# A change to a kernel

A Trainium2 kernel in raw Bass. Each change is traced through the code before it is run; then its result is given, and at the end why.

## The inputs

From the reference program:

~~~python
kernel_name = 'mk_adaln_ffn_d1_seqx_r4_1af548'
~~~

The reference program's inputs, by name, type and shape:

~~~text
x: float32 [64, 64, 256]
cond_1024: float32 [64, 256]
L0_cond_gate_w: float32 [768, 4]
L0_cond_gate_b: float32 [4]
L0_cond_time_w: float32 [256, 8]
L0_cond_time_b: float32 [8]
L0_cond_ew1: float32 [4, 256, 1024]
L0_cond_eb1: float32 [4, 1024]
L0_cond_ew2: float32 [4, 1024, 256]
L0_cond_eb2: float32 [4, 256]
L0_cond_sw1: float32 [256, 1024]
L0_cond_sb1: float32 [1024]
L0_cond_sw2: float32 [1024, 256]
L0_cond_sb2: float32 [256]
L0_ffn_index_b: int32 [512]
L0_ffn_index_t: int32 [512]
L0_ffn_sw1: float32 [128, 256]
L0_ffn_sb1: float32 [128]
L0_ffn_sw2: float32 [128, 256]
L0_ffn_sb2: float32 [128]
L0_ffn_sw3: float32 [256, 128]
L0_ffn_sb3: float32 [256]
L0_ffn_s_ln_g: float32 [128]
L0_ffn_s_ln_b: float32 [128]
L0_ffn_sg_w: float32 [1, 256]
L0_ffn_sg_b: float32 [1]
L0_ffn_eg_w: float32 [8, 256]
L0_ffn_eg_b: float32 [8]
L0_ffn_exp_bias: float32 [8]
L0_ffn_ew1: float32 [8, 128, 256]
L0_ffn_eb1: float32 [8, 128]
L0_ffn_ew2: float32 [8, 128, 256]
L0_ffn_eb2: float32 [8, 128]
L0_ffn_ew3: float32 [8, 256, 128]
L0_ffn_eb3: float32 [8, 256]
L0_ffn_sel_ln_g: float32 [128]
L0_ffn_sel_ln_b: float32 [128]
~~~

## The kernel

This version passes the check below. Parts that the changes do not touch are left out, as marked.

~~~python
from contextlib import ExitStack, contextmanager
import concourse.bass as bass
from concourse import mybir
F32 = mybir.dt.float32
F16 = mybir.dt.float16
I32 = mybir.dt.int32
ACT = mybir.ActivationFunctionType
ALU = mybir.AluOpType
AX = mybir.AxisListType
P = 128
NB, NT, D = 64, 64, 256
TOK = NB * NT
H = 1024
E, SH = 4, 4
DB, HB = D // P, H // P
HEAD = NT // 3
HP = HEAD + (NT - 2 * HEAD)
WS = 1024.0
CH = 256
NS = TOK // CH
SEG = NT - 2 * HEAD
BS = 3 * SEG
CB = CH // NT
SLOTS = 11
RC = SLOTS * SEG
KEPT = (3, 2, 2, 3)
KEPT0 = (0, 0, 1, 0)
NR = (2 * 3 * NB + E * (SLOTS - 1)) // SLOTS
NRMIN = -(-2 * 2 * NB // SLOTS)
NSLOT = NR * SLOTS
ROW = SLOTS + 1
# ... lines 32 to 44 stand in the diff
FC = 512
NQ = TOK // FC
NH = 2 * NQ
@contextmanager
def by_two(eng, start, end):
    with eng.Fori(0, (end - start) // 2) as i:
        yield i * 2 + start
def program(nc, a):
    with ExitStack() as ctx:
        def sb(name, shape, dt=F32):
            return ctx.enter_context(nc.sbuf_tensor(name, shape, dt))
# ... lines 56 to 62 stand in the diff
        xs = sb("xs", [P, 2, 2 * DB, CH], F16)
        ytmp = sb("ytmp", [P, 2, DB, CH])
        ident = sb("ident", [P, P])
        onesm = sb("onesm", [P, P])
        tri = sb("tri", [P, P])
        stage = sb("stage", [P, 2, 1024])
        F0 = sb("F0", [P, 1024], F16)
        V0 = sb("V0", [P, 2, D], F16)
        w3e = sb("w3e", [P, FE, D])
        b1 = sb("b1", [P, (E + 1) * HB])
        b2 = sb("b2", [P, (E + 1) * DB])
# ... lines 74 to 79 stand in the diff
        fb1 = sb("fb1", [P, NJ])
        fb2 = sb("fb2", [P, NJ])
        gam = sb("gam", [P, 2])
        bet = sb("bet", [P, 2])
        gid = sb("gid", [P, MGX], I32)
        sid = sb("sid", [P, MGX], I32)
        f4 = sb("f4", [P, 16, MG])
        kint = sb("kint", [P, 2, MG], I32)
        gams = sb("gams", [P, 2])
# ... lines 89 to 96 stand in the diff
        gsum = lent[:, 0:6 * NB].rearrange("p (d r b) -> p d r b", d=DB, r=3)
        gin = lent[:, 6 * NB:12 * NB].rearrange("p (k b) -> p k b", b=NB)
        cond = lent[:, 12 * NB:14 * NB].rearrange("p (d b) -> p d b", d=DB)
        silc = lent[:, 14 * NB:16 * NB].rearrange("p (d b) -> p d b", d=DB)
        prep = stage[:, :, :].rearrange("p a b -> p (a b)")
        iot = prep[:, 0:MX]
        kdiag = prep[:, MX:MX + M].rearrange("p (g t) -> p g t", g=MG)
        kcmp = prep[:, MX + M:MX + 2 * M]
        oh16 = prep[:, MX:MX + MG * MX // 2].bitcast(F16).rearrange("p (g s) -> p g s", g=MG)
        f5 = prep[:, 1920:1920 + 3 * MGX].rearrange("p (n g) -> p n g", g=MGX)
        gcol = prep[:, 1936:1936 + MGX].bitcast(I32)
        slate = acc[:, :, NS1 * CB * BS:NB * BS]
        trow = acc[0:1, 0, 14 * CB * BS:14 * CB * BS + NSLOT]
        G = lease[0:NB, 0:28 * E].rearrange("p (n e) -> p n e", e=E)
        gcnt = lease[0:NB, 28 * E:28 * E + E * NCNT].rearrange("p (e n) -> p e n", n=NCNT)
        gw = lease[:, 208:208 + 3 * DB * E].rearrange("p (k e) -> p k e", e=E)
        tw = lease[:, 232:232 + 2 * DB * E].rearrange("p (k e) -> p k e", e=2 * E)
        c0b = lease[:, :]
        f0w = F0[:, :].bitcast(F32)
# ... lines 116 to 128 stand in the diff
        psy2 = ctx.enter_context(nc.psum_tensor("ps_out", [P, 2, 512], F32))
        psy = [psy2[:, j, :] for j in range(2)]
        psg = ctx.enter_context(nc.psum_tensor("ps_small", [P, 512], F32))
        pst = ctx.enter_context(nc.psum_tensor("ps_turn", [P, 512], F32))
        zeros = hbuf[:, 0, 0, 0:2, :].rearrange("p h c -> p (h c)")
        def w1(e, part, db, hb):
            return W[:, bass.ds(e * WE + (part * 2048 + db * 1024 + hb * P), P)]
        def w2(e, part, hb, db):
            return W[:, bass.ds(e * WE + (4096 + part * 2048 + hb * D + db * P), P)]
        def fw(part, which, db):
            at = (part * 2 + which) * 2 * P + db * P
            return F0[:, at:at + P]
# ... lines 141 to 171 left out
        ce_mm, ce_made, ce8_out, gcol_out = sem("ce_mm"), sem("ce_made"), sem("ce8_out"), sem("gcol_out")
        c0_mm, c0_ready = sem("c0_mm"), sem("c0_ready")
        xc_in = [sem(f"xc_in{q}") for q in range(2)]
        xc_out = [sem(f"xc_out{q}") for q in range(2)]
        xc_made = sem("xc_made")
        dv = sem("dv")
        cond_exp = sem("cond_exp")
        gate_in = sem("gate_in")
        gate_mm = sem("gate_mm")
        gate_log = sem("gate_log")
# ... lines 182 to 187 stand in the diff
        sums_done = sem("sums_done")
        pool_step = sem("pool_step")
        block = ctx.enter_context(nc.Block())
        R0 = NS1
        def half_x(f):
            b, t = slice(f * CB, (f + 1) * CB), slice(f * CH, (f + 1) * CH)
            return (a["xT"][:, :, t], x32[:, :, t], x32[:, :, t].rearrange("p d (b t) -> p d b t", t=NT),
                    xtok[:, 0:DB, b, :], xtok[:, DB:2 * DB, b, :], 1.0)
        def quarter_w1(c):
            h = slice(c * 2 * P, (c + 1) * 2 * P)
            v = [t.rearrange("p (k h) -> p k h", k=DB)[:, :, h]
                 for t in (ws32[:, 0:2048], W[:, SH * WE:SH * WE + 2048], W[:, SH * WE + 2048:SH * WE + 4096])]
            return (a["sw1"].rearrange("(k p) h -> p k h", p=P)[:, :, h], v[0], *v, WS)
        def half_w2(c):
            at = SH * WE + 4096 + c * 1024
            src = ws32[:, 2048 + c * 1024:3072 + c * 1024]
            return (a["sw2"][c * 512:(c + 1) * 512, :].rearrange("(k p) d -> p k d", p=P),
                    src.rearrange("p (k d) -> p k d", d=D), src, W[:, at:at + 1024], W[:, at + 2048:at + 3072], WS)
        opening = [half_x(0)] + [quarter_w1(c) for c in range(4)] + [half_x(1), half_w2(0), half_w2(1)]
        def piece_src(n):
            if n < 4 * E:
# ... lines 209 to 213 left out
        def piece_size(n):
            return 512 if n == 4 * E else 1024
        NPIECE = 4 * E + 1
        def expert_loops(eng, start, step):
            for r in range(start, NRMIN):
                step(r, r % 2)
                if r == NRMIN - 4:
                    count = chunk_count(eng)
                    parity = eng.value_load(tab[0:1, NR * ROW + 1:NR * ROW + 2], min_val=0, max_val=1)
                    other = eng.value_load(tab[0:1, NR * ROW + 3:NR * ROW + 4], min_val=0, max_val=1)
# ... lines 224 to 230 left out
        def x_piece(q):
            b = slice(q * 8, (q + 1) * 8)
            return (x32[:, :, q * 512:(q + 1) * 512].rearrange("p d (b t) -> p d b t", t=NT),
                    xtok[:, 0:DB, b, :], xtok[:, DB:2 * DB, b, :])
        def chunk_count(eng):
            return eng.value_load(tab[0:1, NR * ROW:NR * ROW + 1], min_val=NRMIN - 2, max_val=NR - 2) + 2
        SW = W32[:, 0:E * WE // 2]
        def take(base, lo, shape, dt=F32):
# ... lines 239 to 241 left out
            words = n if dt is not F16 else n // 2
# ... lines 243 to 251 left out
        CR, GR = 3, 6
        chl = take(SW, 0, [CR, 2 * DB, FC], F16)
        ghl = take(SW, 3072, [GR, 2, FC], F16)
# ... lines 255 to 265 left out
        xw = X[:, :, :].bitcast(F32)
        moe, moe2, xg = yw[:, 0:D], yw[:, D:2 * D], yw[:, 2 * D:3 * D]
        ce8 = yw[0:FE, 3 * D:4 * D]
        stf = stage[:, :, :].rearrange("p a b -> p (a b)")
        ctab = stf[0:1, 0:MX].bitcast(I32)
# ... lines 271 to 289 left out
        Cm = take(stf, 1280, [P], F16)
# ... lines 291 to 310 left out
        PARTS = ((0, 4), (4, 4), (8, 1))
        MAGIC = float(0x5f3759df)
# ... lines 313 to 318 left out
        def last_bank(j):
            bank = (ps1[3][:, :], ps1[2][:, :], psy[0], pst[:, :], psg[:, :])[j // 2]
            return bank[:, j % 2 * D:(j % 2 + 1) * D]
        def row_bank(k, n):
            pair = (ps1[0], ps1[1]) if k in (5, 7) else (pst, psg)
            return pair[n // 2][:, n % 2 * D:(n % 2 + 1) * D]
        def fwg(j, which, db):
            at = ((j * 2 + which) * DB + db) * P
            return fwr[:, at:at + P]
        def summed(k):
            return atok[:, :, k * (FC // NT):(k + 1) * (FC // NT), :]
        def halves(k, part):
            return chl[:, k % CR, part * DB:(part + 1) * DB, :].rearrange("p d (b t) -> p d b t", t=NT)
        def column(at):
            return acc[:, :, bass.ds(at, 1)]
        def groups_of(eng, body):
            eng.wait_ge(rows_ready, 1)
            groups = eng.value_load(tab[0:1, NR * ROW + 2:NR * ROW + 3], min_val=1, max_val=MGX)
# ... lines 337 to 387 left out
        def stage2_act(act):
# ... lines 389 to 423 left out
            def gcentre(g, n):
# ... lines 425 to 429 left out
                cols = slice(PARTS[n][0] * P, (PARTS[n][0] + PARTS[n][1]) * P)
                nc.scalar.activation(sqg[:, cols], centre_bank(n), ACT.Square).then_inc(gsq_ready, 1)
# ... lines 432 to 473 left out
        def stage2_pe(pe, output_late):
            pe.wait_ge(const2_ready, 1)
            def first(k):
                pe.wait_ge(c_hi, k + 1)
                for which in range(2):
# ... lines 479 to 481 left out
                    for xp, wp in ((0, 0), (0, 1), (1, 0)):
                        if which == 0 and xp == 1:
                            pe.wait_ge(c_lo, k + 1)
                        for db in range(DB):
                            mm = pe.matmul(ps1[which][:, :], fw(wp, which, db), chl[:, k % CR, 2 * xp + db, :],
                                           start=(n == 0), stop=(n == 5))
                            n += 1
                    mm.then_inc(ab_done[which], 1)
            def centre(k):
# ... lines 491 to 495 left out
                for part in range(2):
                    mm = pe.matmul(psy[0], Cm, ghl[:, k % GR, part, :], start=(part == 0), stop=(part == 1))
                mm.then_inc(c_done, 1)
            def variance(k):
# ... lines 500 to 502 left out
                for n in range(MG):
                    mm = pe.matmul(psy[1][:, k * MG + n:k * MG + n + 1], sq[:, k % 2, n * P:(n + 1) * P],
                                   onesm[:, 0:1], start=True, stop=True)
                mm.then_inc(var_mm, 1)
            def second(k):
# ... lines 508 to 513 left out
                for n in range(MG):
                    for i, (gp, vp) in enumerate(((0, 0), (0, 1), (1, 0))):
                        mm = pe.matmul(row_bank(k, n), ghl[:, k % GR, gp, n * P:(n + 1) * P], V0[:, vp, :],
                                       start=(i == 0), stop=(i == 2))
                mm.then_inc(u_done, 1)
            def router(g):
                pe.wait_ge(cg_pool, g + 1)
                for db in range(DB):
                    pe.matmul(ps1[2][:, P:P + 9], cgT[:, db, :], rwr[:, db, :],
                              start=(db == 0), stop=(db == DB - 1))
            def gfirst(g, s):
                if s >= 2:
                    pe.wait_ge(gg_made, g * 5 + (s - 1))
                for j in range(SETS[s][0], SETS[s][0] + SETS[s][1]):
                    for which in range(2):
                        for db in range(DB):
                            mm = pe.matmul(product(which, j), fwg(j, which, db), cgT[:, db, :],
                                           start=(db == 0), stop=(db == DB - 1))
                mm.then_inc(gab_done, 1)
            def turn_hot(g):
                pe.wait_ge(hot2_ready, g + 1)
                pe.wait_ge(var_taken, NQ // 2)
                pe.transpose(psy[1][0:FE, 0:P], roh, ident[:, :]).then_inc(hot_turned, 1)
# ... lines 537 to 543 left out
            def gvariance(g):
                pe.wait_ge(gsq_ready, g * 3 + 3)
                for j in range(NJ):
                    mm = pe.matmul(psy[0][:, D + j:D + j + 1], sqg[:, j * P:(j + 1) * P], onesm[:, 0:1],
                                   start=True, stop=True)
                mm.then_inc(gvar_mm, 1)
# ... lines 550 to 552 left out
            def gsecond(g):
                for j in range(NJ):
# ... lines 555 to 559 left out
                    mm = pe.matmul(last_bank(j), gcg32[:, j * P:(j + 1) * P], w, start=True, stop=True)
                    if j % 2 == 1 or j == NJ - 1:
                        mm.then_inc(gu_done, 1)
# ... lines 563 to 608 left out
        def stage2_dve(dve, link, late_store):
            def inverse_root(step, out, tm, qm):
                step(nc.vector.tensor_scalar(out.bitcast(I32), tm.bitcast(I32), -0.5, MAGIC, ALU.mult, ALU.add))
# ... lines 612 to 678 left out
            def choose(g):
# ... lines 680 to 682 left out
                glink(nc.vector.tensor_reduce(rm[:, 0:1], rsel, AX.X, ALU.max))
                glink(nc.vector.scalar_tensor_tensor(rcand, rsel, rm[:, 0:1], io8, ALU.is_equal, ALU.mult))
                glink(nc.vector.tensor_reduce(rm[:, 1:2], rcand, AX.X, ALU.min))
# ... lines 686 to 688 left out
                glink(nc.vector.tensor_reduce(rm[:, 5:6], rcand, AX.X, ALU.add))
# ... lines 690 to 711 left out
            def mixed(g):
# ... lines 713 to 717 left out
                for j in range(1, NJ):
# ... lines 719 to 721 left out
                    part = (moe, moe2)[j % 2]
                    nc.vector.scalar_tensor_tensor(part, last_bank(j), rse[:, j - 1:j], part, ALU.mult,
# ... lines 724 to 781 left out
        def stage2_pool(pool, link):
            pool.wait_ge(rows_ready, 1)
            link(nc.gpsimd.tensor_scalar(Cm32, ident[:, :], -1.0 / FH, None, ALU.add))
# ... lines 785 to 787 left out
            regs = [pool.alloc_register(f"pool_column{j}") for j in range(8)]
            groups = pool.value_load(tab[0:1, NR * ROW + 2:NR * ROW + 3], min_val=1, max_val=MGX)
            def gather(g):
                nc.gpsimd.indirect_dma_start(
                    out=xg, out_offset=None, in_=a["xR"],
                    in_offset=bass.IndirectOffsetOnAxis(ap=gid[:, g:g + 1], axis=0)).then_inc(xg_in, 16)
                for at in range(0, P, 8):
                    pool.load(regs, ctab[0:1, g * P + at:g * P + at + 8])
                    cols = [pool.snap(x, min_val=0, max_val=COLS - 1) for x in regs]
                    for j in range(8):
                        i = nc.gpsimd.tensor_copy(cgT[:, :, at + j:at + j + 1], column(cols[j]))
                i.then_inc(cg_pool, 1)
            def scatter(g):
                pool.wait_ge(moe_ready, g + 1)
                nc.gpsimd.indirect_dma_start(
                    out=a["out"], out_offset=bass.IndirectOffsetOnAxis(ap=sid[:, g:g + 1], axis=0),
                    in_=moe, in_offset=None, bounds_check=TOK - 1, oob_is_err=False).then_inc(scat_done, 16)
# ... lines 805 to 856 left out
        def _(act):
# ... lines 858 to 865 left out
            def gelus(g, e, size=CH, js=range(4)):
                first = isinstance(g, int) and g == 0
                for j in js:
# ... lines 869 to 871 left out
                    for k in range(2):
                        hb = 2 * j + k
                        i = nc.scalar.activation(
                            h32[:, j, k * size:(k + 1) * size], ps1[j][:, k * size:(k + 1) * size],
                            ACT.Gelu_apprx_tanh, bias=b1[:, bass.ds(e * HB + hb, 1)], scale=1.0 / WS)
                    i.then_inc(h32_ready, 1)
            def store(g, parity):
                act.wait_ge(y_done, g + 1)
                for db in range(DB):
                    i = nc.scalar.activation(
                        atok[:, db, bass.ds(g * CB, CB), :],
                        psy[parity][:, db * CH:(db + 1) * CH].rearrange("p (b t) -> p b t", t=NT),
                        ACT.Identity, bias=b2[:, SH * DB + db:SH * DB + db + 1], scale=1.0 / WS)
                i.then_inc(y_taken, 1)
            def high_piece(e, k):
                act.wait_ge(wr_in[k % 2], e * 32 + 16 * (k // 2 + 1))
                at = k * 1024 + (2048 if k >= 2 else 0)
                nc.scalar.activation(W[:, bass.ds(e * WE + at, 1024)], stage[:, k % 2, :], ACT.Copy,
                                     scale=WS).then_inc(hi_ready, 1)
            def high_f0():
                act.wait_ge(wr_in[0], 16 * (2 * E + 1))
# ... lines 893 to 897 left out
            gelus(0, SH)
            open_high(6, 8)
            high_x(1)
            gelus(1, SH)
            store(0, 0)
            high_x(2)
            gelus(2, SH)
# ... lines 905 to 908 left out
            def weigh(e, pieces=((), ())):
                for u in range(2):
                    gelus(e * 2 + (3 + u), SH)
# ... lines 912 to 921 left out
            for g, n in ((7, 8), (8, 11), (9, 14)):
                gelus(g, SH, js=(0, 1))
                high_piece(n // 4, n % 4)
                gelus(g, SH, js=(2, 3))
# ... lines 926 to 932 left out
            for g in range(9, NS1 - 1):
                gelus(g + 1, SH)
# ... lines 935 to 940 left out
            nc.scalar.activation(c0b, psg[:, D:2 * D], ACT.Copy).then_inc(c0_ready, 1)
            def expert_of(eng, r):
                return eng.value_load(tab[0:1, bass.ds(r * ROW + SLOTS, 1)], min_val=0, max_val=E - 1)
            def bias(r, parity):
# ... lines 945 to 948 left out
                for db in range(DB):
                    i = nc.scalar.activation(
                        ytmp[:, bass.ds(parity, 1), db, 0:RC].rearrange("p o c -> p (o c)"),
                        psy2[:, bass.ds(parity, 1), db * RC:(db + 1) * RC].rearrange("p o c -> p (o c)"),
                        ACT.Identity, bias=b2[:, bass.ds(e * DB + db, 1)], scale=1.0 / WS)
# ... lines 954 to 964 left out
            gelus(last + (R0 + 1), SH)
            bias(last, parity)
            gelus(last + (R0 + 2), SH)
            stage2_act(act)
        @block.tensor
        def _(pe):
            def hidden(g, e, rhs, size=CH):
                first = isinstance(g, int) and g == 0
                for j in range(4):
                    if not first:
                        pe.wait_ge(h32_ready, g * 4 + (j - 3))
                    else:
                        pe.wait_ge(w_split, j + 2)
                    for k in range(2):
                        hb = 2 * j + k
                        out = ps1[j][:, k * size:(k + 1) * size]
                        n = 0
                        for wp, xp in ((0, 0), (0, 1), (1, 0)):
                            for db in range(DB):
                                mm = pe.matmul(out, w1(e, wp, db, hb), rhs(xp, db),
                                               start=(n == 0), stop=(n == 5))
                                n += 1
                    mm.then_inc(l1_done, 1)
# ... lines 988 to 994 stand in the diff
                pe.wait_ge(x_staged, r + 1)
                hidden(r + R0, expert_of(r), lambda xp, db: xs[:, parity, 2 * xp + db, 0:RC], RC)
            def output(g, e, parity, size=CH):
                if not (isinstance(g, int) and g < 2):
                    pe.wait_ge(y_taken, g - 1)
                pe.wait_ge(h_ready, g * 4 + 4)
                for db in range(DB):
                    out = psy2[:, bass.ds(parity, 1), db * size:(db + 1) * size].rearrange("p o c -> p (o c)")
                    n = 0
                    for hb in range(HB):
                        for wp, hp in ((0, 0), (0, 1), (1, 0)):
                            h = hbuf[:, bass.ds(parity, 1), hp, hb, 0:size].rearrange("p o c -> p (o c)")
                            mm = pe.matmul(out, w2(e, wp, hb, db), h, start=(n == 0), stop=(n == 3 * HB - 1))
                            n += 1
                mm.then_inc(y_done, 1)
            pe.wait_ge(zeros_ready, 1)
            for n in range(WARM):
                pe.matmul(pst[:, :], zeros[:, 0:P], zeros, start=True, stop=True)
# ... lines 1013 to 1016 left out
            output(0, SH, 0)
            hidden_shared(2)
            output(1, SH, 1)
            with pe.Fori(1, 4) as q:
                hidden_shared(q * 2 + 1)
                output(q * 2, SH, 0)
                pe.wait_ge(x_split, q + 1)
                hidden_shared(q * 2 + 2)
                output(q * 2 + 1, SH, 1)
            hidden_shared(9)
            output(8, SH, 0)
            pe.wait_ge(small_in, 8 * 16)
            pe.wait_ge(gate_in, 1)
            for k in range(3 * DB):
                pe.matmul(psg[0:NB, 0:E], gin[:, k, :], gw[:, k, :], start=(k == 0), stop=(k == 3 * DB - 1))
            for k in range(DB):
                mm = pe.matmul(psg[0:NB, 8:8 + 2 * E], silc[:, k, :], tw[:, k, :], start=(k == 0), stop=(k == DB - 1))
            mm.then_inc(gate_mm, 1)
            hidden_shared(10)
            output(9, SH, 1)
            pe.wait_ge(sel_ready, 1)
# ... lines 1038 to 1046 stand in the diff
                    pe.matmul(psy[1][:, D:2 * D], mean0, vg, start=True, stop=True)
# ... lines 1048 to 1060 stand in the diff
            pe.wait_ge(ce_made, 1)
            output(11, SH, 1)
            hidden_shared(13)
            output(12, SH, 0)
            pe.wait_ge(slots_ready, 1)
            pe.matmul(psg[:, D:2 * D], betrep, w30, start=True, stop=False)
            pe.matmul(psg[:, D:2 * D], onesm[0:1, :], b3s, start=False, stop=True).then_inc(c0_mm, 1)
            pe.wait_ge(r_split, 4 * E)
            hidden_expert(0, 0)
            output(NS1 - 1, SH, 1)
            def key():
                pe.wait_ge(key_ready, 1)
                for g in range(MG):
                    mm = pe.matmul(pst[:, g * P:(g + 1) * P], onesm[:, :], kdiag[:, g, :], start=True, stop=True)
                mm.then_inc(key_mm, 1)
            def place():
# ... lines 1077 to 1079 left out
                pe.matmul(psg[:, 0:2 * MG], tri[:, :], both, start=True, stop=True)
                pe.matmul(psg[:, 2 * MG:4 * MG], onesm[:, :], both, start=True, stop=True).then_inc(place_mm, 1)
            def pack():
                pe.wait_ge(place_ready, 1)
                for j in range(MGX):
                    for g in range(MG):
                        mm = pe.matmul(psg[:, 16 + 4 * j:20 + 4 * j], oh16[:, g, j * P:(j + 1) * P], vals[:, g, :],
                                       start=(g == 0), stop=(g == MG - 1))
                mm.then_inc(pack_mm, 1)
            def step(r, parity):
                hidden_expert(r, parity)
                output(r + (R0 - 1), expert_of(r - 1), 1 - parity, RC)
                if r == 14:
                    key()
                if r == 18:
                    place()
                if r == 20:
                    pack()
# ... lines 1098 to 1105 stand in the diff
            output(last + R0, expert_of(last), parity, RC)
            hidden_late(1)
            output_late(0)
            pe.wait_ge(h32_ready, late * 4 + 6)
            stage2_pe(pe, output_late)
        @block.vector
        def _(dve):
            steps = [0]
            def link(i):
                steps[0] += 1
                i.then_inc(dv, 1)
                dve.wait_ge(dv, steps[0])
# ... lines 1118 to 1128 left out
            def splits(g, parity, size=CH, js=range(4)):
                if not (isinstance(g, int) and g < 2):
                    dve.wait_ge(y_done, g - 1)
                for j in js:
                    dve.wait_ge(h32_ready, g * 4 + (j + 1))
                    src = h32[:, j, 0:2 * size].rearrange("p (k t) -> p k t", k=2)
                    hi, lo = (hbuf[:, bass.ds(parity, 1), part, 2 * j:2 * j + 2, 0:size]
                              .rearrange("p o k t -> p (o k) t") for part in range(2))
# ... lines 1137 to 1139 left out
            def low_piece(e, k):
                dve.wait_ge(hi_ready, e * 4 + (k + 1))
                at = k * 1024 + (2048 if k >= 2 else 0)
                nc.vector.scalar_tensor_tensor(W[:, bass.ds(e * WE + (at + 2048), 1024)], stage[:, k % 2, :], WS,
                                               W[:, bass.ds(e * WE + at, 1024)],
                                               ALU.mult, ALU.subtract).then_inc(r_split, 1)
            def low_f0():
                dve.wait_ge(hi_ready, 4 * E + 1)
                nc.vector.scalar_tensor_tensor(F0[:, 512:1024], stage[:, 0, 0:512], WS, F0[:, 0:512],
                                               ALU.mult, ALU.subtract).then_inc(r_split, 1)
            def sums(q):
                if q > 0:
                    dve.wait_ge(x_in[q], 16)
                v = x32[:, :, q * 512:(q + 1) * 512].rearrange("p d (b t) -> p d b t", t=NT)
                for r, (lo, hi) in enumerate(((0, HEAD), (HEAD, HP), (HP, NT))):
                    i = nc.vector.tensor_reduce(gsum[:, :, r, q * 8:(q + 1) * 8], v[:, :, :, lo:hi],
                                                AX.X, ALU.add)
# ... lines 1157 to 1187 left out
            link(nc.vector.tensor_scalar(gin[:, 0:DB, :], gin[:, 0:DB, :], 1.0 / NT, None, ALU.mult))
# ... lines 1189 to 1207 left out
            link(nc.vector.tensor_tensor(G[:, 0, :], psg[0:NB, 0:E], gb[:, :], ALU.add))
            link(nc.vector.tensor_tensor(G[:, 1, :], psg[0:NB, 8:8 + E], tb[:, 0:E], ALU.add))
            link(nc.vector.tensor_tensor(G[:, 5, :], psg[0:NB, 8 + E:8 + 2 * E], tb[:, E:2 * E], ALU.add))
            link(nc.vector.scalar_tensor_tensor(G[:, 2, :], G[:, 1, :], 1.0, G[:, 0, :], ALU.add, ALU.mult))
            link(nc.vector.tensor_tensor(G[:, 2, :], G[:, 2, :], G[:, 5, :], ALU.add))
            link(nc.vector.tensor_reduce(G[:, 3, 1:2], G[:, 2, :], AX.X, ALU.max))
            nc.vector.tensor_scalar(G[:, 3, 0:1], G[:, 3, 1:2], -1.0, None, ALU.mult).then_inc(gate_log, 1)
            dve.wait_ge(gate_exp, 1)
            link(nc.vector.tensor_reduce(G[:, 3, 2:3], G[:, 4, :], AX.X, ALU.add))
            link(nc.vector.reciprocal(G[:, 3, 3:4], G[:, 3, 2:3]))
            link(nc.vector.tensor_scalar(G[:, 6, :], G[:, 4, :], G[:, 3, 3:4], None, ALU.mult))
            for n, (score, pick) in enumerate(((6, 7), (10, 8))):
                link(nc.vector.tensor_reduce(G[:, 11, n:n + 1], G[:, score, :], AX.X, ALU.max))
                link(nc.vector.scalar_tensor_tensor(G[:, 12, :], G[:, score, :], G[:, 11, n:n + 1], G[:, 20, :],
                                                    ALU.is_equal, ALU.mult))
                link(nc.vector.tensor_reduce(G[:, 13, n:n + 1], G[:, 12, :], AX.X, ALU.min))
# ... lines 1224 to 1229 left out
            link(nc.vector.tensor_tensor(G[:, 14, 0:1], G[:, 11, 0:1], G[:, 11, 1:2], ALU.add))
            link(nc.vector.tensor_scalar(G[:, 14, 0:1], G[:, 14, 0:1], 1e-8, None, ALU.add))
            link(nc.vector.reciprocal(G[:, 14, 1:2], G[:, 14, 0:1]))
            link(nc.vector.scalar_tensor_tensor(G[:, 15, :], G[:, 6, :], G[:, 14, 1:2], G[:, 9, :],
                                                ALU.mult, ALU.mult))
            splits(10, 0)
            dve.wait_ge(w3_in, 4 * 16)
            dve.wait_ge(gain_ready, 1)
            nc.vector.tensor_scalar(vg, w30, gams[:, 0:1], None, ALU.mult).then_inc(vg_ready, 1)
            dve.wait_ge(rank_mm, 1)
# ... lines 1240 to 1246 stand in the diff
                link(nc.vector.tensor_tensor(G[:, 19, e:e + 1], G[:, 19, e - 1:e], G[:, 18, e - 1:e], ALU.add))
            link(nc.vector.tensor_tensor(G[:, 22, :], G[:, 16, :], G[:, 24, :], ALU.mult))
            link(nc.vector.scalar_tensor_tensor(G[:, 22, :], G[:, 19, :], float(SLOTS), G[:, 22, :],
                                                ALU.mult, ALU.add))
            link(nc.vector.tensor_scalar(G[:, 23, :], G[:, 9, :], -1e4, 1e4, ALU.mult, ALU.add))
            link(nc.vector.tensor_tensor(G[:, 22, :], G[:, 22, :], G[:, 23, :], ALU.add))
# ... lines 1253 to 1281 stand in the diff
            link(nc.vector.tensor_tensor(ce[:, 1, :], ce[:, 1, :], ce[:, 2, :], ALU.add))
            link(nc.vector.tensor_tensor(ce[:, 1, :], ce[:, 1, :], ce[:, 3, :], ALU.add))
            link(nc.vector.tensor_copy(tv[:, :, SLOTS], ce[:, 1, :]))
            total, even = G[0:1, 27, 0:1], G[0:1, 27, 1:2]
            link(nc.vector.tensor_tensor(total, G[0:1, 19, E - 1:E], G[0:1, 18, E - 1:E], ALU.add))
            link(nc.vector.tensor_scalar(ce[:, 0, 0:NR // 2], siota[0:1, 0:NR:2], total, None, ALU.is_lt))
            link(nc.vector.tensor_reduce(even, ce[:, 0, 0:NR // 2], AX.X, ALU.add))
            link(nc.vector.tensor_scalar(even, even, -2.0, 1.0, ALU.mult, ALU.add))
            link(nc.vector.tensor_tensor(even, even, total, ALU.add))
            link(nc.vector.tensor_scalar(total, total, -2.0, None, ALU.add))
            link(nc.vector.tensor_scalar(G[0:1, 27, 2:3], even, -1.0, 1.0, ALU.mult, ALU.add))
            link(nc.vector.tensor_copy(tab[:, NR * ROW:NR * ROW + 2], G[0:1, 27, 0:2]))
            nc.vector.tensor_copy(tab[:, NR * ROW + 3:NR * ROW + 4], G[0:1, 27, 2:3]).then_inc(slots_ready, 1)
# ... lines 1295 to 1298 left out
            def index():
# ... lines 1300 to 1303 left out
                link(nc.vector.tensor_scalar(tt, kk, 0.0, float(NT), ALU.is_lt, ALU.mult))
                link(nc.vector.tensor_tensor(kk, kk, tt, ALU.add))
                link(nc.vector.tensor_scalar(tt, kk, float(NT - 1), None, ALU.is_le))
                link(nc.vector.scalar_tensor_tensor(tt, kk, 0.0, tt, ALU.is_ge, ALU.mult))
                link(nc.vector.tensor_tensor(t0, t0, t1, ALU.mult))
                link(nc.vector.tensor_scalar(f4[:, 13, :], kb, 2.0, None, ALU.mult))
                link(nc.vector.scalar_tensor_tensor(kb, kb, float(NT), kt, ALU.mult, ALU.add))
                for edge, move in ((HEAD, NT - 2 * HEAD), (2 * HEAD, HEAD - NT)):
                    link(nc.vector.tensor_scalar(t1, kt, float(edge), float(move), ALU.is_ge, ALU.mult))
                    link(nc.vector.tensor_tensor(kb, kb, t1, ALU.add))
                link(nc.vector.scalar_tensor_tensor(kb, kb, -2.0 * TOK, t0, ALU.add, ALU.mult))
                for g in range(MG):
                    i = nc.vector.tensor_scalar(kdiag[:, g, :], ident[:, :], kb[:, g:g + 1], None, ALU.mult)
                i.then_inc(key_ready, 1)
            def compare(lo, hi):
                dve.wait_ge(key_mm, 1)
                dve.wait_ge(iot_ready, 1)
                for m in range(lo, hi):
                    link(nc.vector.scalar_tensor_tensor(kcmp, pst[:, :], kb[:, m:m + 1], iot[:, MX - M:MX],
                                                        ALU.is_equal, ALU.mult))
                    link(nc.vector.tensor_reduce(f4[:, 0, m:m + 1], kcmp, AX.X, ALU.min))
            def valid():
# ... lines 1326 to 1328 left out
                link(nc.vector.tensor_scalar(f4[:, 4, :], kb, 2.0 * TOK + 1.0, None, ALU.add))
                link(nc.vector.scalar_tensor_tensor(f4[:, 2, :], f4[:, 4, :], float(NS1 * CH), f4[:, 3, :],
# ... lines 1331 to 1336 left out
            def placed():
                dve.wait_ge(place_mm, 1)
                total, front, rank = f4[:, 5:7, :], f4[:, 7:9, :], f4[:, 9:11, :]
                link(nc.vector.tensor_copy(total, psg[:, 2 * MG:4 * MG].rearrange("p (n g) -> p n g", g=MG)))
# ... lines 1341 to 1344 left out
                link(nc.vector.tensor_tensor(rank, psg[:, 0:2 * MG].rearrange("p (n g) -> p n g", g=MG), front, ALU.add))
                early, every, cut, slot = f4[:, 9, :], f4[:, 10, :], f4[:, 11, :], f4[:, 14, :]
                link(nc.vector.tensor_scalar(cut, early, float(P), None, ALU.min))
                link(nc.vector.scalar_tensor_tensor(slot, every, float(P), cut, ALU.add, ALU.subtract))
                link(nc.vector.scalar_tensor_tensor(cut, early, float(P), f4[:, 2, :], ALU.is_lt, ALU.mult))
# ... lines 1350 to 1357 left out
            def listed():
                dve.wait_ge(pack_mm, 1)
                packed = psg[:, 16:16 + 4 * MGX].rearrange("p (g v u) -> p g v u", v=2, u=2)
                link(nc.vector.tensor_reduce(f5[:, 0, :], packed[:, :, 0, :], AX.X, ALU.add))
                link(nc.vector.tensor_reduce(f5[:, 1, :], packed[:, :, 1, :], AX.X, ALU.add))
                link(nc.vector.tensor_copy(gcol, f5[:, 1, :]))
                link(nc.vector.tensor_scalar(f5[:, 1, :], f5[:, 0, :], 0.0, 2.0 * TOK, ALU.is_equal, ALU.mult))
# ... lines 1365 to 1371 left out
                link(nc.vector.tensor_scalar(few, few, float(P), None, ALU.min))
                link(nc.vector.scalar_tensor_tensor(rest, every, -float(M), few, ALU.add, ALU.subtract))
                link(nc.vector.tensor_scalar(f4[0:1, 15, :], f4[0:1, 1, :], rest, None, ALU.is_lt))
                link(nc.vector.tensor_reduce(few, f4[0:1, 15, :], AX.X, ALU.add))
                link(nc.vector.tensor_scalar(few, few, 1.0, None, ALU.add))
                nc.vector.tensor_copy(tab[:, NR * ROW + 2:NR * ROW + 3], few).then_inc(rows_ready, 1)
            dve.wait_ge(slots_ready, 1)
            regs = [dve.alloc_register(f"slot_address{j}") for j in range(SLOTS)]
            def add_slots(r, parity):
                dve.load(regs, tab[0:1, bass.ds(r * ROW, SLOTS)])
                cols = [dve.snap(x, min_val=0, max_val=COLS - SEG) for x in regs]
# ... lines 1383 to 1385 left out
                for j in range(SLOTS):
                    at = acc[:, :, bass.ds(cols[j], SEG)]
                    y = ytmp[:, bass.ds(parity, 1), :, j * SEG:(j + 1) * SEG].rearrange("p o d c -> p (o d) c")
                    i = nc.vector.scalar_tensor_tensor(at, y, wrow[:, bass.ds(r * SLOTS + j, 1)], at,
# ... lines 1390 to 1396 left out
            def add_const(j):
# ... lines 1398 to 1400 left out
                nc.vector.tensor_tensor(v, v, c0b.unsqueeze(1).to_broadcast([P, MG, D]),
# ... lines 1402 to 1420 left out
            def late_store(n):
                dve.wait_ge(y_done, last + (R0 + 2 + n))
                at = NB - (NL - n) * CB
                for db in range(DB):
                    y = psy2[:, bass.ds(other if n == 0 else parity, 1), db * CH:(db + 1) * CH]
                    kept = atok[:, db, at:at + CB, :]
                    i = nc.vector.scalar_tensor_tensor(kept, y.rearrange("p o (b t) -> p (o b) t", t=NT), 1.0 / WS, kept,
# ... lines 1428 to 1435 left out
            stage2_dve(dve, link, late_store)
        @block.gpsimd
        def _(pool):
            steps = [0]
            def link(i):
                steps[0] += 1
                i.then_inc(pool_step, 1)
                pool.wait_ge(pool_step, steps[0])
            def count_up(out, pattern, base, channel):
                link(nc.gpsimd.iota(out, pattern=pattern, base=base, channel_multiplier=channel,
# ... lines 1446 to 1454 stand in the diff
            link(nc.gpsimd.affine_select(out=tri[:, :], in_=onesm[:, :], compare_op=ALU.is_gt, fill=0.0,
                                         base=0, pattern=[[1, P]], channel_multiplier=-1))
            count_up(siota, [[1, NSLOT]], 0, 0)
            count_up(G[:, 20, :], [[1, E]], -E, 0)
            for e in range(E):
                link(nc.gpsimd.memset(G[:, 24, e:e + 1], float(KEPT[e])))
                count_up(G[:, 25, e:e + 1], [[0, 1]], SEG * KEPT0[e] + FAR, BS)
            link(nc.gpsimd.memset(G[:, 19, :], 0.0))
# ... lines 1463 to 1468 stand in the diff
            for e in range(FE):
                link(nc.gpsimd.tensor_copy(betm[:, e, e:e + 1], bet[:, 1:2]))
            nc.gpsimd.memset(tab[:, :], 0).then_inc(const_ready, 1)
            pool.wait_ge(slots_ready, 1)
            regs = [pool.alloc_register(f"pool_address{j}") for j in range(SLOTS)]
            def stage_columns(r, parity):
                if r == 14:
                    for q in range(2):
# ... lines 1477 to 1484 stand in the diff
                    i = nc.gpsimd.tensor_copy(xs[:, parity, :, j * SEG:(j + 1) * SEG],
                                              X[:, :, bass.ds(cols[j], SEG)])
                i.then_inc(x_staged, 1)
            stage_columns(0, 0)
            stage_columns(1, 1)
            pool.wait_ge(c0_mm, 1)
            link(nc.gpsimd.memset(slate, 0.0))
            for db in range(DB):
                nc.gpsimd.tensor_scalar(slate[:, db, :], slate[:, db, :], b2[:, SH * DB + db:SH * DB + db + 1], None, ALU.add)
            for c in (0, BS - 1):
                nc.gpsimd.memset(acols[:, :, 0:NS1 * CB, c:c + 1], 0.0)
            nc.gpsimd.memset(acc[:, :, NB * BS:COLS], 0.0).then_inc(spare_ready, 1)
            expert_loops(pool, 2, stage_columns)
            stage2_pool(pool, link)
def kernel(**inputs):
# ... lines 1500 to 1503 left out
    order = np.r_[0:HEAD, 2 * HEAD:NT, HEAD:2 * HEAD]
    x = v["x"][:, order, :].reshape(TOK, D)
# ... lines 1506 to 1509 left out
    arrays = {
        "xT": x.T.reshape(DB, P, TOK).transpose(1, 0, 2),
# ... lines 1512 to 1530 left out
    a["out"] = nc.dram_tensor("out_rows", (TOK, D), F32, kind="ExternalOutput").ap()
    a["xc"] = nc.dram_tensor("moved_rows", (NQ, P, MG * D), F32, kind="Internal").ap()
    a["ce8"] = nc.dram_tensor("expert_rows", (FE, D), F32, kind="Internal").ap()
    a["gcols"] = nc.dram_tensor("gather_columns", (MX,), I32, kind="Internal").ap()
    program(nc, a)
    r = run(nc, [{f"in_{n}": q for n, q in arrays.items()}], core_ids=[0])
    got = np.asarray(r.results[0]["out_rows"]).reshape(NB, NT, D)
    return got[:, np.argsort(order), :]
~~~

## The check

Each version is built for the chip and then run in the instruction-level simulator with its race detector on. The run must end, and the outputs must be finite and agree with the reference within bounds. A version can fail by a data race, a semaphore race, a deadlock, NaN or inf, wrong values, a read of memory that it has not written, or a refusal by the build. The simulator fills memory that was never written with NaN and refuses most reads of bytes that still belong to an earlier tile. The race detector takes semaphore waits and drains, with what follows from them, as order. Queue order serves between TensorE's matmuls and transposes, except in the row-tile case below; on another engine it does not order a compute instruction's write after an earlier compute instruction's read, whatever the distance. It also counts as data races, when nothing orders them, two engines on one PSUM bank and 32-partition quadrant, reads included; two matmuls from different row tiles of one tiling mode into one bank and quadrant; and two Pool instructions in which different Q7 cores both read or both write the same 16 partitions, the cores being counted from each operand's start partition. A wait on an engine's compute instruction covers its earlier compute instructions. Most reads of SBUF or PSUM bytes last written under another tensor's name are refused, padding included.

## Change 1, to the kernel above

~~~diff
--- before.py
+++ after.py
@@ -32,13 +32,15 @@
 NCNT = -(-3 * NB // SLOTS)
 FAR = 16384
 COLS = NB * BS + SLOTS * SEG + 6
+XC = TOK + SEG + 2
 WE = 8192
 FE, FH, M = 8, 128, 512
 MG = M // P
 EPS = 1e-5
+ROUND = 12582912.0
 NJ = FE + 1
 NL = 2
-WARM = 14
+WARM = 11
 NS1 = NS - NL
 MGX = MG + 1
 MX = MGX * P
@@ -56,7 +58,7 @@
         def sem(name):
             return ctx.enter_context(nc.semaphore(name))
         W = sb("W", [P, (E + 1) * WE], F16)
-        X = sb("X", [P, 2 * DB, COLS], F16)
+        X = sb("X", [P, 2 * DB, XC], F16)
         acc = sb("acc", [P, DB, COLS])
         hbuf = sb("hbuf", [P, 2, 2, HB, CH], F16)
         h32 = sb("h32", [P, 4, 2 * CH])
@@ -74,6 +76,7 @@
         wrow = sb("wrow", [P, NSLOT])
         vals = sb("vals", [P, MG, 4], F16)
         tab = sb("tab", [1, NR * ROW + 4], I32)
+        xtab = sb("xtab", [1, NSLOT], I32)
         gb = sb("gb", [NB, E])
         tb = sb("tb", [NB, 2 * E])
         lease = sb("lease", [P, D])
@@ -89,8 +92,7 @@
         W32 = W[:, :].bitcast(F32)
         ws32 = W32[:, WE // 2:WE]
         x32 = W32[:, WE:WE + DB * TOK].rearrange("p (d t) -> p d t", d=DB)
-        xcols = X[:, :, 0:NB * BS].rearrange("p k (b s) -> p k b s", s=BS)
-        xtok = xcols[:, :, :, 1:1 + NT]
+        xtok = X[:, :, 1:1 + TOK].rearrange("p k (b t) -> p k b t", t=NT)
         acols = acc[:, :, 0:NB * BS].rearrange("p k (b s) -> p k b s", s=BS)
         atok = acols[:, :, :, 1:1 + NT]
         lent = acc[:, 0, 10 * CB * BS:10 * CB * BS + 16 * NB]
@@ -116,13 +118,15 @@
         w30, vg, ce8w = f0w[:, 0:D], f0w[:, D:2 * D], f0w[0:FE, D:2 * D]
         late = [acc[:, 1, q * CB * BS:(q + 1) * CB * BS] for q in range(12, 15)]
         b3e, betrep, mean0, b3s = late[0][0:FE, 0:D], late[1][:, 0:P], late[1][:, P:2 * P], late[2][0:1, 0:D]
+        ident2 = acc[0:NB, 1, 15 * CB * BS:15 * CB * BS + P]
         xsw = xs[:, :, :, :].rearrange("p a b c -> p (a b c)")
-        hot = xsw[0:NB, 0:2 * NSLOT].rearrange("p (u s) -> p u s", u=2)
-        siota = xsw[0:NB, 2 * NSLOT:4 * NSLOT].bitcast(F32)
+        hot = xsw[:, 0:2 * NSLOT].rearrange("p (u s) -> p u s", u=2)
+        siota = xsw[:, 2 * NSLOT:4 * NSLOT].bitcast(F32)
         betm = xsw[:, 4 * NSLOT:4 * NSLOT + 2 * FE * FE].bitcast(F32).rearrange("p (e f) -> p e f", f=FE)
         yw = ytmp[:, :, :, :].rearrange("p a b c -> p (a b c)")
-        lhs = yw[0:NB, 0:260].bitcast(F16).rearrange("p (u k c) -> p u k c", u=2, k=2)
-        lval = yw[0:NB, 260:390]
+        lhs = yw[:, 0:260].bitcast(F16).rearrange("p (u k c) -> p u k c", u=2, k=2)
+        lval = yw[:, 260:390]
+        pair = yw[:, 390:390 + 2 * 12].rearrange("p (n u) -> p n u", u=2)
         srow = yw[0:1, 512:512 + NSLOT]
         fa = yw[0:1, 0:NSLOT]
         ps1 = [ctx.enter_context(nc.psum_tensor(f"ps_hidden{j}", [P, 512], F32)) for j in range(4)]
@@ -182,6 +186,7 @@
         gate_exp = sem("gate_exp")
         sel_ready = sem("sel_ready")
         rank_mm = sem("rank_mm")
+        rows_known, rows_doubled = sem("rows_known"), sem("rows_doubled")
         hot_ready = sem("hot_ready")
         tab_mm = sem("tab_mm")
         iot_ready = sem("iot_ready")
@@ -988,7 +993,7 @@
             def hidden_shared(g):
                 if isinstance(g, int) and g % 2 == 0 and g >= 2:
                     pe.wait_ge(x_split, g // 2)
-                hidden(g, SH, lambda xp, db: xtok[:, 2 * xp + db, bass.ds(g * CB, CB), :])
+                hidden(g, SH, lambda xp, db: X[:, 2 * xp + db, bass.ds(g * CH + 1, CH)])
             def expert_of(r):
                 return pe.value_load(tab[0:1, bass.ds(r * ROW + SLOTS, 1)], min_val=0, max_val=E - 1)
             def hidden_expert(r, parity):
@@ -1038,9 +1043,12 @@
             pe.matmul(psg[0:NB, 0:E], tri[0:NB, 0:NB], G[:, 9, :], start=True, stop=True)
             pe.matmul(psg[0:NB, 8:8 + E], onesm[0:NB, 0:NB], G[:, 9, :], start=True, stop=True).then_inc(rank_mm, 1)
             hidden_shared(11)
+            pe.wait_ge(rows_known, 1)
+            pe.matmul(psg[:, 64:64 + 12 * E], ident2, G[:, 15:27, :].rearrange("p n e -> p (n e)"),
+                      start=True, stop=True).then_inc(rows_doubled, 1)
             output(10, SH, 0)
-            for e in range(E):
-                if e == 2:
+            for u in range(2):
+                if u == 1:
                     pe.wait_ge(w3_in, 4 * 16)
                     pe.wait_ge(vg_ready, 1)
                     pe.wait_ge(y_taken, 10)
@@ -1048,13 +1056,13 @@
                     for f in range(FE):
                         pe.matmul(psy[1][0:FE, 0:D], betm[:, f, :], w3e[:, f, :], start=(f == 0), stop=False)
                     pe.matmul(psy[1][0:FE, 0:D], ident[0:FE, 0:FE], b3e, start=False, stop=True).then_inc(ce_mm, 1)
-                pe.wait_ge(hot_ready, e + 1)
+                pe.wait_ge(hot_ready, u + 1)
                 for part in range(2):
-                    pe.matmul(psg[0:1, 0:NSLOT], lhs[:, e % 2, part, 0:1], hot[:, e % 2, :],
-                              start=(e == 0 and part == 0), stop=(e == E - 1 and part == 1))
+                    pe.matmul(psg[0:1, 0:NSLOT], lhs[:, u, part, 0:1], hot[:, u, :],
+                              start=(u == 0 and part == 0), stop=(u == 1 and part == 1))
                 for part in range(2):
-                    mm = pe.matmul(pst[:, 0:NSLOT], lhs[:, e % 2, part, 1:1 + P], hot[:, e % 2, :],
-                                   start=(e == 0 and part == 0), stop=(e == E - 1 and part == 1))
+                    mm = pe.matmul(pst[:, 0:NSLOT], lhs[:, u, part, 1:1 + P], hot[:, u, :],
+                                   start=(u == 0 and part == 0), stop=(u == 1 and part == 1))
                 mm.then_inc(tab_mm, 1)
             hidden_shared(12)
             pe.wait_ge(v_taken, 1)
@@ -1098,8 +1106,8 @@
             last, parity, other = expert_loops(pe, 1, step)
             late = last + (R0 + 1)
             def hidden_late(n):
-                at = NB - (NL - n) * CB
-                hidden(late + n, SH, lambda xp, db: xtok[:, 2 * xp + db, at:at + CB, :])
+                at = 1 + TOK - (NL - n) * CH
+                hidden(late + n, SH, lambda xp, db: X[:, 2 * xp + db, at:at + CH])
             def output_late(n):
                 output(late + n, SH, other if n == 0 else parity)
             hidden_late(0)
@@ -1240,7 +1248,7 @@
             link(nc.vector.tensor_copy(G[:, 16, :], psg[0:NB, 0:E]))
             link(nc.vector.tensor_tensor(G[:, 17, :], psg[0:NB, 8:8 + E], G[:, 24, :], ALU.mult))
             for e in range(E):
-                link(nc.vector.tensor_scalar(gcnt[:, e, :], siota[:, 0:NCNT * SLOTS:SLOTS], G[:, 17, e:e + 1],
+                link(nc.vector.tensor_scalar(gcnt[:, e, :], siota[0:NB, 0:NCNT * SLOTS:SLOTS], G[:, 17, e:e + 1],
                                              None, ALU.is_lt))
             link(nc.vector.tensor_reduce(G[:, 18, :], gcnt[:, :, :], AX.X, ALU.add))
             for e in range(1, E):
@@ -1253,29 +1261,36 @@
             link(nc.vector.tensor_tensor(G[:, 23, :], G[:, 22, :], G[:, 24, :], ALU.add))
             link(nc.vector.scalar_tensor_tensor(G[:, 26, :], G[:, 22, :], -float(SEG), G[:, 25, :],
                                                 ALU.mult, ALU.add))
-            link(nc.vector.tensor_tensor(G[:, 26, :], G[:, 26, :], G[:, 9, :], ALU.mult))
-            for e in range(E):
-                if e >= 2:
-                    dve.wait_ge(tab_mm, e - 1)
-                link(nc.vector.tensor_scalar(hot[:, e % 2, :], siota, G[:, 22, e:e + 1], None, ALU.is_ge))
-                link(nc.vector.scalar_tensor_tensor(hot[:, e % 2, :], siota, G[:, 23, e:e + 1], hot[:, e % 2, :],
+            nc.vector.tensor_tensor(G[:, 26, :], G[:, 26, :], G[:, 9, :], ALU.mult).then_inc(rows_known, 1)
+            dve.wait_ge(rows_doubled, 1)
+            doubled = psg[:, 64:64 + 12 * E].rearrange("p (n e) -> p n e", e=E)
+            for h in range(2):
+                link(nc.vector.tensor_copy(pair[h * NB:(h + 1) * NB, :, :], doubled[h * NB:(h + 1) * NB, :, h:E:2]))
+            for u in range(2):
+                link(nc.vector.tensor_scalar(hot[:, u, :], siota, pair[:, 7, u:u + 1], None, ALU.is_ge))
+                link(nc.vector.scalar_tensor_tensor(hot[:, u, :], siota, pair[:, 8, u:u + 1], hot[:, u, :],
                                                     ALU.is_lt, ALU.mult))
-                link(nc.vector.tensor_copy(lval[:, 0:1], G[:, 26, e:e + 1]))
-                link(nc.vector.tensor_copy(lval[:, 1:1 + P], G[:, 15, e:e + 1].to_broadcast([NB, P])))
-                link(nc.vector.tensor_copy(lhs[:, e % 2, 0, 0:1 + P], lval[:, 0:1 + P]))
-                nc.vector.tensor_tensor(lhs[:, e % 2, 1, 0:1 + P], lval[:, 0:1 + P], lhs[:, e % 2, 0, 0:1 + P],
+                link(nc.vector.tensor_copy(lval[:, 0:1], pair[:, 11, u:u + 1]))
+                link(nc.vector.tensor_copy(lval[:, 1:1 + P], pair[:, 0, u:u + 1].to_broadcast([P, P])))
+                link(nc.vector.tensor_copy(lhs[:, u, 0, 0:1 + P], lval[:, 0:1 + P]))
+                nc.vector.tensor_tensor(lhs[:, u, 1, 0:1 + P], lval[:, 0:1 + P], lhs[:, u, 0, 0:1 + P],
                                         ALU.subtract).then_inc(hot_ready, 1)
             dve.wait_ge(v_hi, 1)
             dve.wait_ge(ce_made, 1)
             nc.vector.tensor_tensor(V0[:, 1, :], psy[1][:, D:2 * D], V0[:, 0, :], ALU.subtract).then_inc(v_taken, 1)
             splits(11, 1)
-            dve.wait_ge(tab_mm, E)
+            dve.wait_ge(tab_mm, 2)
             link(nc.vector.tensor_copy(wrow[:, :], pst[:, 0:NSLOT]))
             link(nc.vector.tensor_tensor(fa, psg[0:1, 0:NSLOT], trow, ALU.add))
             link(nc.vector.scalar_tensor_tensor(fa, psg[0:1, 0:NSLOT], 0.5, fa, ALU.is_gt, ALU.mult))
             link(nc.vector.tensor_tensor(fa, fa, srow, ALU.add))
             tv = tab[:, 0:NR * ROW].rearrange("p (r k) -> p r k", k=ROW)
             link(nc.vector.tensor_copy(tv[:, :, 0:SLOTS], fa.rearrange("p (r j) -> p r j", j=SLOTS)))
+            link(nc.vector.tensor_scalar(srow, fa, 1.0 / BS, 0.5 / BS - 0.5, ALU.mult, ALU.add))
+            link(nc.vector.tensor_scalar(srow, srow, ROUND, None, ALU.add))
+            link(nc.vector.tensor_scalar(srow, srow, -ROUND, None, ALU.add))
+            link(nc.vector.scalar_tensor_tensor(fa, srow, -2.0, fa, ALU.mult, ALU.add))
+            link(nc.vector.tensor_scalar(xtab[:, :], fa, float(TOK), None, ALU.min))
             ce = yw[0:1, 0:4 * NR].rearrange("p (k r) -> p k r", k=4)
             for e in range(1, E):
                 link(nc.vector.tensor_scalar(ce[:, e, :], siota[0:1, 0:NR], G[0:1, 19, e:e + 1], None, ALU.is_ge))
@@ -1446,9 +1461,8 @@
                                     allow_small_or_imprecise_dtypes=True))
             pool.wait_ge(small_in, 8 * 16)
             nc.gpsimd.tensor_scalar(gams[:, :], gam[:, :], WS, None, ALU.mult).then_inc(gain_ready, 1)
-            for c in (0, BS - 1):
-                link(nc.gpsimd.memset(xcols[:, :, :, c:c + 1], 0.0))
-            link(nc.gpsimd.memset(X[:, :, NB * BS:COLS], 0.0))
+            link(nc.gpsimd.memset(X[:, :, 0:1], 0.0))
+            link(nc.gpsimd.memset(X[:, :, 1 + TOK:XC], 0.0))
             link(nc.gpsimd.memset(onesm[:, :], 1.0))
             link(nc.gpsimd.affine_select(out=ident[:, :], in_=onesm[:, :], compare_op=ALU.is_equal, fill=0.0,
                                          base=0, pattern=[[1, P]], channel_multiplier=-1))
@@ -1463,6 +1477,8 @@
             count_up(trow, [[RC, NR], [0, SLOTS]], -FAR - NB * BS, 0)
             count_up(srow, [[0, NR], [SEG, SLOTS]], NB * BS, 0)
             count_up(f4[:, 1, :], [[P, MG]], -M, 1)
+            for h in range(2):
+                link(nc.gpsimd.tensor_copy(ident2[:, h * NB:(h + 1) * NB], ident[0:NB, 0:NB]))
             link(nc.gpsimd.tensor_scalar(mean0, ident[:, :], -1.0 / FH, None, ALU.add))
             link(nc.gpsimd.tensor_scalar(betrep, onesm[:, :], bet[:, 0:1], None, ALU.mult))
             link(nc.gpsimd.memset(betm, 0.0))
@@ -1477,8 +1493,8 @@
                         pool.wait_ge(xc_out[q], 16 * (NQ // 2))
                     nc.gpsimd.iota(iot, pattern=[[1, MX]], base=-MX, channel_multiplier=0,
                                    allow_small_or_imprecise_dtypes=True).then_inc(iot_ready, 1)
-                pool.load(regs, tab[0:1, bass.ds(r * ROW, SLOTS)])
-                cols = [pool.snap(x, min_val=0, max_val=COLS - SEG) for x in regs]
+                pool.load(regs, xtab[0:1, bass.ds(r * SLOTS, SLOTS)])
+                cols = [pool.snap(x, min_val=0, max_val=XC - SEG) for x in regs]
                 if not (isinstance(r, int) and r < 2):
                     pool.wait_ge(l1_done, r * 4 + (R0 * 4 - 4))
                 for j in range(SLOTS):
~~~

### Trace

1. Hunks in order.
- Constants: `XC = TOK + SEG + 2` = 4120, `ROUND`, `WARM` 14→11.
- `X` narrows from COLS = 4224+242+6 = 4472 to 4120 columns. `xtab` [1, 418] is new. `xtok` becomes a contiguous view of X.
- `ident2` lies in `acc[0:64, 1, 3960:4088]`. `hot`, `siota`, `lhs`, `lval` widen to 128 partitions, and `pair` is at yw 390:414.
- Semaphores `rows_known` and `rows_doubled` are added.
- PE: shared and late moving operands read X directly. A doubling matmul goes into psg 64:112. The table loop shrinks from four trips to two.
- DVE: `siota[0:NB…]`, the pair copies, two table trips, `tab_mm` 2, and the `xtab` arithmetic.
- Pool: new X pad memsets, an ident2 build, and addresses loaded from `xtab`.

2. Space and shapes. NR = 424//11 = 38, so NSLOT = 418. X gives back 352·4·2 = 2816 bytes and xtab takes 1672, so the total falls. Users of X through `xw` stand in omitted lines; whether they fit 8240 words cannot be read here.

3. Does X addressing match? The moving operand `bass.ds(g * CH + 1, CH)` gives g=0 columns 1..256, g=7 1793..2048, g=13 3329..3584. The late chunks start at `1 + TOK - (NL - n) * CH`, 3585 and 3841, ending at 4096. `xtok` starts at 1 as well, so the split writers and the readers agree. An odd fp16 start is 2-byte aligned, which the Trainium skill's operand alignment rule allows.

4. Is `xtab` right? An acc column is 66b + 22k, and its X column is that minus 2b. `1.0 / BS, 0.5 / BS - 0.5` gives b − 0.492 for k=0, b − 0.159 for k=1 and b + 0.174 for k=2. Adding ROUND and removing it in separate fp32 instructions yields b in all three. For b=63, k=2: 4202 − 126 = 4076, and 22 columns end at 4097, the zeroed pad. Spare slots (4224 and up) are cut by `min` to 4096; 4096+22 = 4118 ≤ 4120. At k=0 column 64b holds the previous batch's last token rather than zero; its result lands in acc's pad column, outside `atok`, and is finite. `max_val=XC - SEG` = 4098 holds. Addresses are correct.

5. `srow` is overwritten after its last printed use by linked DVE instructions, and `ce` reuses `fa` only after `xtab` is written. `xtab` precedes `.then_inc(slots_ready, 1)` in a linked chain, and Pool waits on that semaphore.

6. ident2's bytes: `late` covers acc chunks 12 to 14 of plane 1, `trow` is in plane 0, and ident2 is in chunk 15 of plane 1. `slate` (3696:4224) overwrites it only after `pool.wait_ge(c0_mm, 1)`, which follows the doubling matmul on PE. No conflict.

7. Could the doubling matmul collide in bank psg? DVE's rank reads of psg (rows 16, 17) are linked ahead of `rows_known`, which PE awaits. DVE reads `doubled` after `rows_doubled`. PE's next psg write waits for `hot_ready` 1, behind the linked pair copies. Engines alternate on this bank, so this suspicion falls away.

8. Do waits cycle? PE order is rank matmul, hidden_shared(11), `rows_known`, doubling, output(10). hidden_shared(11) needs h32_ready up to 44, the gelus of chunk 10. DVE reaches `rows_known` after splits(10) and rank_mm, both served earlier. output(10) needs h_ready 44, from those splits. For u=1 PE needs y_taken 10, vg_ready and hot_ready 2; DVE now runs both trips without a `tab_mm` wait, since each u has its own slot. `tab_mm` reaches 2, as awaited. No cycle is seen in printed lines.

9. Pair arithmetic. Output row m is G[m mod 64], and `h:E:2` puts e = h + 2u into pair column u. Indices 0, 7, 8, 11 are rows 15, 22, 23, 26. Contracting 128 partitions over two trips equals the old 64 over four. `siota` is now generated over all 128 partitions by the same iota, and `gcnt` slices it to NB. Values agree.

10. Are all the bytes of the new operand written? `G[:, 15:27, :]` reads rows 15 to 26, lease columns 60:108, on 64 partitions. Printed writers: row 15 (DVE after G 14), 16, 17, 18, 19 (Pool memset and DVE), 20 (`count_up(G[:, 20, :]`), 22, 23, 24 and 25 (Pool loop), 26 (the `rows_known` instruction). Row 21, columns 84:88, has none.

11. Can another line close row 21? The Pool constants are printed without a gap from the X memsets to `const_ready`; they touch only rows 20, 24, 25, 19, with no fill of lease. `gcnt` starts at column 112 and `gw` at 208, so neither covers 84:88. The DVE run from the rank copies to row 26 is printed whole and names no row 21. The omitted gate lines finish rows 7, 10, 8 and 9; a write of 21 there cannot be excluded, but no printed line of the earlier code ever reads that row, so earlier code had no visible need of it.

12. Effect if unwritten: the matmul takes NaN-filled words for four moving columns. Contraction is per column, so psg 88:92 becomes NaN and the pair copies carry it into `pair[:, 6, :]`. Nothing reads `pair` row 6, so the outputs would stay right, but the check also refuses the read of unwritten memory itself.

13. Remaining: the WARM cut only drops warm-up matmuls into pst. X pad memsets touch columns 0 and 4097:4120, disjoint from the split columns 1..4096. `hot` and `siota` in xs are overwritten by Pool only after `slots_ready`, behind `tab_mm` 2.

14. Weighing: addressing, order, banks and semaphores close. The one access without a printed writer is row 21 of G in the doubling matmul, which on every schedule would read never-written words. The forecast is that this read is refused, with an omitted writer as the main doubt.

Verdict before the run: it reads memory that it has not written, or goes out of bounds (chance of passing: 38 in 100).

### Result

The version read memory that it had not written, or went out of bounds.

~~~text
RuntimeError: Attempt to read data for sbuf tensor lease (id: 28) accessed memory that's partially uninitialized
~~~

## Trying a fix

Step 10 found this fault: the message's tensor `lease` holds `G`, and the doubling matmul reads `G[:, 15:27, :]`, in which row 21, columns 84:88, has no writer. A repair must fill that row before `const_ready`, beside the memset of row 19.

~~~diff
--- before.py
+++ after.py
@@ -1475,4 +1475,5 @@
                 count_up(G[:, 25, e:e + 1], [[0, 1]], SEG * KEPT0[e] + FAR, BS)
             link(nc.gpsimd.memset(G[:, 19, :], 0.0))
+            link(nc.gpsimd.memset(G[:, 21, :], 0.0))
             count_up(trow, [[RC, NR], [0, SLOTS]], -FAR - NB * BS, 0)
             count_up(srow, [[0, NR], [SEG, SLOTS]], NB * BS, 0)
~~~

The linked memset gives row 21 zeros on all 64 partitions in the Pool chain before `const_ready`; the other eleven rows have printed writers, so the matmul reads only written words. `pair[:, 6, :]` becomes zero and stays unused. No space is added, and the counts of `link` adjust themselves. The main doubt is a second fault hidden behind this read, likely in left-out users of the narrower `X`. Chance of passing: 85 in 100.

The patched version passed the check.

The run confirms that row 21 was the only unwritten read that stopped the simulator; the patched version was not run on a chip. The patch cures that read and gives up nothing of the change, at the price of one small Pool memset. "A repair must fill that row before `const_ready`" is too strong: a fill ordered ahead of `rows_known`, or a doubling operand that leaves row 21 out, would also do.

## Why change 1 failed

The check's own rule decides the case: a version can fail by a read of memory that it has not written, and here the doubling matmul's read fails, whether or not the result is used. Before the change, no printed line read row 21; PE took the single row `G[:, 9, :]`, and the table loop took single columns of rows 15, 22, 23 and 26.

By the code, only the checker objects: each output column depends on its own moving column, and nothing reads `pair[:, 6, :]`.

The trace in hindsight. The forecast of the trace was right. Step 10 decided it by listing the writers of rows 15 to 26. Step 12 rightly kept the two effects apart: a stray value confined to `pair[:, 6, :]`, and a read that is refused anyway.

The recounts hold: NR 38, NSLOT 418, XC 4120, ident2 at 3960:4088, the last batch's X window from 4076 up to 4097, `h32_ready` 44. One sentence of step 4 is false for b=0: there column 64b is column 0, the zeroed pad, not a previous batch's token. The step also leaves out that at k=2, for every b below 63, the window's last column holds the next batch's first token; that result too lands in a pad column of `acc`, outside `atok`.

Step 11 rested partly on left-out gate lines, where "a write of 21 there cannot be excluded"; the failing run settles that none covers the whole row before the read. Step 2 left the users of `xw` open; the pass of the patched version raises no objection to them in the simulator.

To carry over. When a change replaces reads of single rows of a scratch tensor by one operand over a whole range of rows, list a writer for every row in the range, including rows whose results nobody uses.
